# A change to a kernel

A Trainium2 kernel in raw Bass. Each change is traced through the code before it is run; then its result is given, and at the end why.

## The inputs

From the reference program:

~~~python
kernel_name = 'mk_decoder_preln_d1_seqx_r4_b41b0b'
~~~

The reference program's inputs, by name, type and shape:

~~~text
x: float32 [2, 512, 512]
ctx_2048: float32 [2, 1024, 512]
L0_attn_Wq: float32 [512, 512]
L0_attn_Wk: float32 [512, 512]
L0_attn_Wv: float32 [512, 512]
L0_attn_Wo: float32 [512, 512]
L0_attn_gamma: float32 [32]
L0_attn_beta: float32 [32]
L0_xattn_Wq: float32 [512, 512]
L0_xattn_bq: float32 [512]
L0_xattn_Wkv: float32 [512, 1024]
L0_xattn_bkv: float32 [1024]
L0_xattn_Wp: float32 [512, 512]
L0_xattn_bp: float32 [512]
L0_ffn_gate_w: float32 [8, 512]
L0_ffn_w1: float32 [8, 352, 512]
L0_ffn_w2: float32 [8, 352, 512]
L0_ffn_w3: float32 [8, 512, 352]
L0_ffn_sw1: float32 [704, 512]
L0_ffn_sw2: float32 [704, 512]
L0_ffn_sw3: float32 [512, 704]
~~~

## The kernel

This version passes the check below. Parts that the changes do not touch are left out, as marked.

~~~python
from contextlib import ExitStack
from math import log
import concourse.bass as bass
# ... lines 4 to 12 stand in the diff
ABSMAX = bass.bass_isa.ReduceOp.absmax
P = 128
B, S, C = 2, 512, 512
TOKENS = B * S
TT = TOKENS // P
H, D = 16, 32
CK = C // P
HG = C // P
GH = P // D
BT = S // P
KEYS = 2 * 1024
KT = KEYS // P
# ... lines 25 to 33 left out
def constants(nc, ctx):
    def sb(name, shape, dt):
        return ctx.enter_context(nc.sbuf_tensor(name, shape, dt))
# ... lines 37 to 41 left out
    made = ctx.enter_context(nc.semaphore("const_made"))
    with nc.Block(no_gpsimd_drain=True) as block:
        @block.gpsimd
        def _(pool):
            nc.gpsimd.memset(minus_half[:, :], -0.5)
            nc.gpsimd.memset(ident[:, :], 0.0).then_inc(made, 1)
            nc.gpsimd.memset(mask[:, :], 1.0).then_inc(made, 1)
            pool.wait_ge(made, 2)
            nc.gpsimd.affine_select(out=ident[:, :], in_=ident[:, :], compare_op=ALU.not_equal, fill=1.0, base=0,
                                    pattern=[[-1, P]], channel_multiplier=1).then_inc(made, 1)
            nc.gpsimd.affine_select(out=mask[:, :], in_=mask[:, :], compare_op=ALU.is_ge, fill=0.0, base=0,
                                    pattern=[[1, P]], channel_multiplier=-1).then_inc(made, 1)
            pool.wait_ge(made, 4)
            nc.gpsimd.tensor_copy(ident_bf[:, :], ident[:, :]).then_inc(made, 1)
            pool.wait_ge(made, 5)
# ... lines 57 to 61 left out
def self_attention(nc, x_dram, w_dram, gamma_dram, beta_dram, wkv_dram, wkv_in, stage, x_res, ident, mask, minus_half):
    with ExitStack() as ctx:
        def sb(name, shape, dt):
            return ctx.enter_context(nc.sbuf_tensor(name, shape, dt))
        def psum(name, shape, dt):
            return ctx.enter_context(nc.psum_tensor(name, shape, dt))
        def sem(name):
            return ctx.enter_context(nc.semaphore("sa_" + name))
        w_hi = sb("sa_w_hi", [P, 4, CK, C], F32R)
        w_lo = sb("sa_w_lo", [P, 4, CK, C], F32R)
        att = stage[:, :, :].rearrange("p (k h) n -> p k h n", k=BT)
        w_raw = att[:, :, :, :]
# ... lines 74 to 82 left out
        y = sb("sa_y", [P, 2, 2 * H, D], F32)
        sq = sb("sa_sq", [P, 2, 2 * H, D], F32)
        msum = sb("sa_msum", [P, 2, 2 * H], F32)
        vsum = sb("sa_vsum", [P, 2, 2 * H], F32)
        root = sb("sa_root", [P, 2, 2 * H], F32)
# ... lines 88 to 94 stand in the diff
        rec = sb("sa_rec", [P, S], F32)
        oT_hi = sb("sa_oT_hi", [P, HG, S], F32R)
        oT_lo = sb("sa_oT_lo", [P, HG, S], F32R)
        o32 = sb("sa_o32", [P, S], F32)
        tb = [psum(f"sa_tb{i}", [P, 512], F32) for i in range(2)]
        pj = [psum(f"sa_pj{i}", [P, 512], F32) for i in range(2)]
        sc = [psum(f"sa_sc{i}", [P, 512], F32) for i in range(GH)]
        nd = [(pj[0], pj[1]), (tb[0], tb[1])]
# ... lines 103 to 122 left out
        sq_ok = sem("sq_ok")
        vs_ok = sem("vs_ok")
        root_ok = sem("root_ok")
        n_ok = sem("n_ok")
# ... lines 127 to 133 stand in the diff
        av_ok = sem("av_ok")
        o32_ok = sem("o32_ok")
        ohi_ok = sem("ohi_ok")
        olo_ok = sem("olo_ok")
# ... lines 138 to 142 left out
        def _(sp):
            def load_x(b):
                sp.dma_start(x_res[:, BT * b:BT * (b + 1), :], x_tiles[:, BT * b:BT * (b + 1), :]).then_inc(x_in[b], 16)
            def load_w(m):
                sp.dma_start(w_raw[:, m, :, :], w_dram[m].rearrange("(k p) n -> p k n", p=P)).then_inc(w_in[m], 16)
            load_x(0)
            sp.dma_start(gam[:, :], gamma_dram.partition_broadcast(P)).then_inc(gb_in, 16)
            sp.dma_start(bet[:, :], beta_dram.partition_broadcast(P)).then_inc(gb_in, 16)
# ... lines 151 to 155 left out
            sp.wait_ge(av_ok, B * HG * BT)
            wkv = wkv_dram.rearrange("(k p) n -> p k n", p=P)
            for m in range(2):
                sp.dma_start(wkv_place(stage)[:, :, m * C:(m + 1) * C], wkv[:, :, m * C:(m + 1) * C]).then_inc(wkv_in[m], 16)
        @block.gpsimd
        def _(pool):
# ... lines 162 to 168 stand in the diff
                pool.tensor_tensor(rstd[:, tiles], ve[:, tiles], minus_half[:, 0:BT], ALU.pow).then_inc(rstd_ok, 1)
            power(0)
            pool.wait_ge(gb_in, 32)
            pool.wait_ge(w_in[1], 16)
# ... lines 173 to 184 left out
            with pool.Fori(0, B) as b:
                for hg in range(HG):
                    for kt in range(BT):
                        diag = att[:, kt, :, kt * P:(kt + 1) * P]
                        pool.wait_ge(att_ok, (b * HG * BT + hg * BT + kt + 1) * GH)
                        pool.tensor_tensor(diag, diag, mask[:, :].unsqueeze(1).broadcast_to([P, GH, P]),
# ... lines 191 to 197 stand in the diff
            def read_z(b, t):
                n = BT * b + t
                act.wait_ge(zT_ok, n + 1)
                nc.scalar.copy(row_halves(z_hi[:, t % 2, :, :].rearrange("p k n -> p (k n)"), CK),
                               row_halves(tb[turn_bank("z", t)][:, :], CK)).then_inc(zhi_ok, 1)
            def read_qkT(b, t):
                n = BT * b + t
                for i, (what, dst) in enumerate((("q", qT), ("k", kT))):
                    act.wait_ge(qkT_ok, 2 * n + i + 1)
                    nc.scalar.copy(dst[:, :, t * P:(t + 1) * P],
                                   row_halves(tb[turn_bank(what, t)][:, :], HG)).then_inc(qkT_read, 1)
            with act.Fori(0, B) as b:
                read_z(b, 0)
                for t in range(BT):
# ... lines 212 to 221 left out
                    nc.scalar.activation(root[:, t % 2, 0:H], vsum[:, t % 2, 0:H], ACT.Sqrt, bias=eps[:, 0:1])
                    nc.scalar.activation(root[:, t % 2, H:2 * H], vsum[:, t % 2, H:2 * H], ACT.Sqrt, bias=eps[:, 1:2],
                                         scale=1.0 / D).then_inc(root_ok, 1)
                read_qkT(b, BT - 1)
                act.wait_ge(w_split, 3)
                def high_out(hg):
                    act.wait_ge(o32_ok, b * HG + hg + 1)
                    nc.scalar.copy(oT_hi[:, hg, :], o32[:, :]).then_inc(ohi_ok, 1)
                for hg in range(HG):
                    for kt in range(BT):
                        if hg > 0:
                            act.wait_ge(av_ok, (b * HG + hg - 1) * BT + kt + 1)
                        for j in range(GH):
                            act.wait_ge(s_ok, ((b * HG + hg) * BT + kt) * GH + j + 1)
                            nc.scalar.activation(att[:, kt, j, kt * P:S], sc[j][:, kt * P:S],
                                                 ACT.Square).then_inc(att_ok, 1)
                    if hg > 0:
                        high_out(hg - 1)
                high_out(HG - 1)
        @block.vector
        def _(v_):
# ... lines 243 to 247 left out
            def statistics(b):
# ... lines 249 to 252 left out
                tiles = slice(BT * b, BT * (b + 1))
# ... lines 254 to 256 left out
            v_.wait_ge(w_in[0], 16)
            nc.vector.tensor_tensor(w_raw[:, 0, :, :], w_raw[:, 0, :, :],
                                    gam[:, :].unsqueeze(1).broadcast_to([P, CK, C]), ALU.mult).then_inc(gamma_q_ok, 1)
            statistics(1)
# ... lines 261 to 267 stand in the diff
                links[0] = 0
                base = head + b * LINKS
                def norm(t):
# ... lines 271 to 286 left out
                def variances(t):
                    n = BT * b + t
                    v_.wait_ge(qk_read, 2 * n + 2)
                    link(nc.vector.tensor_reduce(msum[:, t % 2, :], y[:, t % 2, :, :], AX_X, ALU.add), base)
                    nc.vector.scalar_tensor_tensor(out=y[:, t % 2, :, :],
                                                   in0=msum[:, t % 2, :].unsqueeze(2).broadcast_to([P, 2 * H, D]),
                                                   scalar=-1.0 / D, in1=y[:, t % 2, :, :],
                                                   op0=ALU.mult, op1=ALU.add).then_inc(c_ok, 1)
                    v_.wait_ge(sq_ok, n + 1)
                    nc.vector.tensor_reduce(vsum[:, t % 2, :], sq[:, t % 2, :, :], AX_X, ALU.add).then_inc(vs_ok, 1)
                def finish_features(t):
# ... lines 298 to 300 left out
                    nc.vector.tensor_tensor(y[:, t % 2, :, :], y[:, t % 2, :, :],
                                            rsq[:, t % 2, :].unsqueeze(2).broadcast_to([P, 2 * H, D]),
# ... lines 303 to 307 left out
                for t in range(BT):
# ... lines 309 to 313 left out
                        v_.wait_ge(qkT_ok, 2 * (BT * b + t - 1))
                    add_beta(t)
                    if t >= 1:
# ... lines 317 to 335 stand in the diff
                        v_.wait_ge(olo_ok, n)
                    nc.vector.tensor_tensor(o32[:, :], num[:, :], rec[:, :], ALU.mult).then_inc(o32_ok, 1)
                    v_.wait_ge(ohi_ok, n + 1)
                    nc.vector.tensor_tensor(oT_lo[:, hg, :], o32[:, :], oT_hi[:, hg, :].bitcast(F32),
# ... lines 340 to 347 left out
        def _(pe):
# ... lines 349 to 355 left out
            def bank_free(b, what, t):
                turn = PE_TURNS.index((what, t))
                if turn >= 2:
# ... lines 359 to 361 left out
                    else:
                        pe.wait_ge(qkT_read, 2 * (BT * b + t) + (what == "k") + 1)
# ... lines 364 to 371 left out
            def transpose_qk(b, t):
                n = BT * b + t
                pe.wait_ge(n_ok, n + 1)
                for i, what in enumerate("qk"):
                    bank_free(b, what, t)
                    for g in range(HG):
                        ins = nc.tensor.transpose(
                            tb[turn_bank(what, t)][:, g * P:(g + 1) * P],
# ... lines 380 to 386 stand in the diff
                    n = BT * b + t
                    if t + 1 < BT:
                        transpose_z(b, t + 1)
# ... lines 390 to 400 left out
                                lambda k: z_lo[:, t % 2, k, :], m, qkv_ok)
                    if t >= 1:
                        transpose_qk(b, t - 1)
# ... lines 404 to 433 stand in the diff
                            lambda k: oT_lo[:, k, t * P:(t + 1) * P], 3, out_ok, groups)
                pe.wait_ge(olo_ok, HG * (b + 1) - 1)
                for t in range(2):
                    output(t, range(HG - 1))
                pe.wait_ge(olo_ok, HG * (b + 1))
                for t in range(2):
                    output(t, [HG - 1])
                for t in range(2, BT):
                    pe.wait_ge(out_read, BT * b + t - 1)
                    output(t, range(HG))
# ... lines 444 to 449 left out
def at_least(n, first):
    return not isinstance(n, int) or n >= first
def wkv_place(stage):
    return stage[:, KT - 2 * CK:KT, :].rearrange("p (k m) c -> p k (m c)", k=CK)
# ... lines 454 to 461 left out
def context_keys_values(nc, ctxT_dram, wkv_in, wq_dram, wq_raw, wq_in, bkv_dram, k_parts, v_raw, v_top,
                        x_res, mv, rstd, minus_half, ident_bf):
    with ExitStack() as ctx:
        def sb(name, shape, dt):
            return ctx.enter_context(nc.sbuf_tensor(name, shape, dt))
        def psum(name, shape, dt):
            return ctx.enter_context(nc.psum_tensor(name, shape, dt))
        def sem(name):
            return ctx.enter_context(nc.semaphore("ck_" + name))
# ... lines 471 to 476 left out
        bias = sb("ck_bias", [P, 2 * C], F32)
        kf = sb("ck_kf", [P, H, D], F32)
        kint = sb("ck_kint", [P, 2, H, D], F32)
        kq = sb("ck_kq", [P, H, D], F32)
        rest = sb("ck_rest", [P, 2, H, D], F32)
        step = sb("ck_step", [P, 2, H], F32)
        rstep = sb("ck_rstep", [P, H], F32)
        parts = sb("ck_parts", [P, 2, H, 3, D], BF16)
# ... lines 485 to 488 left out
        kb = [psum(f"ck_kb{i}", [P, C], F32) for i in range(2)]
        vb = [psum(f"ck_vb{i}", [P, C], F32) for i in range(2)]
        tr = [psum(f"ck_tr{i}", [3 * D, H, P], BF16) for i in range(2)]
# ... lines 492 to 506 left out
        rest_ok = sem("rest_ok")
# ... lines 508 to 512 left out
        top_ok = sem("top_ok")
# ... lines 514 to 520 left out
        TURNS = KT // LOOP_TILES
        LAG = 4
        def tiles(engine, step_of):
# ... lines 524 to 528 left out
            for n in range(KT, KT + LAG):
# ... lines 530 to 533 left out
        def _(sp):
            def load(g, slot):
                sp.dma_start(raw[:, slot, :, :], ctxT[:, :, bass.ds(g * BLOCK_TILES * P, BLOCK_TILES * P)])\
# ... lines 537 to 539 left out
            sp.dma_start(bias[:, :], bkv_dram.partition_broadcast(P)).then_inc(b_in, 16)
            sp.dma_start(wq_raw, wq_dram.rearrange("(k p) n -> p k n", p=P)).then_inc(wq_in, 16)
            with sp.Fori(1, TURNS) as i:
                for slot in range(BLOCKS):
                    sp.wait_ge(clo_ok, (i - 1) * LOOP_TILES + (slot + 1) * BLOCK_TILES)
                    load(i * BLOCKS + slot, slot)
        @block.gpsimd
        def _(pool):
# ... lines 548 to 552 left out
            def step_of(t, n, turn):
                if there(n, KT):
                    if not (isinstance(n, int) and n == 0):
                        low_context(t, n)
                if there(n - 2, KT):
                    u = t % 2
                    pool.wait_ge(kint_ok, n - 1)
                    if at_least(n, 3):
                        pool.wait_ge(rest_ok, n - 2)
                    nc.gpsimd.tensor_tensor(kq[:, :, :], kint[:, u, :, :],
                                            step[:, u, :].unsqueeze(2).broadcast_to([P, H, D]), ALU.mult).then_inc(kq_ok, 1)
                    pool.wait_ge(hi_ok, n - 1)
                    if at_least(n, 4):
                        pool.wait_ge(lo_ok, n - 3)
                    nc.gpsimd.tensor_tensor(rest[:, u, :, :], kq[:, :, :], parts[:, u, :, 0, :],
                                            ALU.subtract).then_inc(rest_ok, 1)
# ... lines 569 to 572 left out
            pool.wait_ge(top_ok, TURNS)
# ... lines 574 to 577 left out
        def _(act):
# ... lines 579 to 584 left out
            def step_of(t, n, turn):
# ... lines 586 to 592 left out
                if there(n - 4, KT):
                    act.wait_ge(tr_ok, n - 3)
                    nc.scalar.copy(k_parts[0:3 * D, :, bass.ds((n - 4) * P, P)], tr[u][:, :, :]).then_inc(tr_read, 1)
                if there(n - 2, KT):
                    act.wait_ge(kq_ok, n - 1)
                    nc.scalar.copy(parts[:, u, :, 0, :], kq[:, :, :]).then_inc(hi_ok, 1)
                    act.wait_ge(rest_ok, n - 1)
                    nc.scalar.copy(parts[:, u, :, 1, :], rest[:, u, :, :]).then_inc(mid_ok, 1)
            tiles(act, step_of)
        @block.vector
        def _(v_):
# ... lines 604 to 606 left out
            def step_of(t, n, turn):
                u = t % 2
                if there(n, KT):
# ... lines 610 to 617 left out
                    nc.vector.tensor_tensor(kf[:, :, :], kb[u][:, :].rearrange("p (h d) -> p h d", h=H),
                                            bias[:, 0:C].rearrange("p (h d) -> p h d", h=H), ALU.add).then_inc(kf_ok, 1)
# ... lines 620 to 628 left out
                    if t == LOOP_TILES - 1 and not isinstance(n, int):
                        v_.wait_ge(top_ok, turn)
                    v_.wait_ge(v_ok, n + 1)
                    nc.vector.tensor_tensor(v_raw[:, bass.ds(n, 1), :].rearrange("p a c -> p (a c)"), vb[u][:, :],
                                            bias[:, C:2 * C], ALU.add).then_inc(vf_ok, 1)
# ... lines 634 to 641 left out
                if turn_done:
                    first = isinstance(n, int)
                    nc.vector.tensor_reduce((own_top if first else turn_top)[:, :],
                                            v_raw[:, bass.ds(n - t, LOOP_TILES), :].rearrange("p t c -> p c t"),
                                            AX_X, ALU.max, apply_absolute_value=True)\
                        .then_inc(top_ok if first else turn_ok, 1)
                    if not first:
                        v_.wait_ge(turn_ok, turn)
                        nc.vector.tensor_tensor(own_top[:, :], own_top[:, :], turn_top[:, :], ALU.max).then_inc(top_ok, 1)
            for m, made in enumerate((wklo_ok, wvlo_ok)):
                v_.wait_ge(whi_ok, m + 1)
                cols = slice(m * C, (m + 1) * C)
                nc.vector.tensor_tensor(w_lo[:, :, cols], w_raw[:, :, cols], w_hi[:, :, cols].bitcast(F32),
                                        ALU.subtract).then_inc(made, 1)
# ... lines 656 to 659 left out
        def _(pe):
            def step_of(t, n, turn):
                u = t % 2
                if there(n, KT):
                    pe.wait_ge(clo_ok, n + 1)
                    for out, m, read, made, lo_in in ((kb, 0, kf_ok, k_ok, wklo_ok), (vb, 1, vf_ok, v_ok, wvlo_ok)):
# ... lines 666 to 673 left out
                        ins.then_inc(made, 1)
# ... lines 675 to 685 left out
def cross_queries(nc, w_raw, w_in, bq_dram, x_res, mv, rstd, q_int, q_step, q_nstep, v_raw, v_int, v_step,
                  ident, ident_bf):
    scale = float(D) ** -0.5
    with ExitStack() as ctx:
        def sb(name, shape, dt):
            return ctx.enter_context(nc.sbuf_tensor(name, shape, dt))
        def psum(name, shape, dt):
            return ctx.enter_context(nc.psum_tensor(name, shape, dt))
        def sem(name):
            return ctx.enter_context(nc.semaphore("cq_" + name))
        w_hi = sb("cq_w_hi", [P, CK, C], F32R)
        w_lo = sb("cq_w_lo", [P, CK, C], F32R)
        bias = sb("cq_bias", [P, C], F32)
# ... lines 699 to 702 left out
        step = sb("cq_step", [P, H], F32)
        rstep = sb("cq_rstep", [P, H], F32)
        q1 = sb("cq_q1", [P, 2, H, D], BF16)
        q3 = sb("cq_q3", [P, 2, H, 3, D], BF16)
        v_rstep = sb("cq_v_rstep", [P, C], F32)
        tz = [psum(f"cq_tz{i}", [P, C], F32) for i in range(2)]
        pq = [psum(f"cq_pq{i}", [P, C], F32) for i in range(2)]
        tq = [psum(f"cq_tq{i}", [3 * D, H, P], BF16) for i in range(2)]
# ... lines 711 to 727 left out
        LAG = 3
        halves = (slice(0, CK // 2), slice(CK // 2, CK))
        V_TILES = KT // TT
        def tiles(engine, step_of):
# ... lines 732 to 736 left out
            for n in range(TT, TT + LAG):
                step_of(n % 2, n)
        @block.sync
        def _(sp):
            sp.dma_start(bias[:, :], bq_dram.partition_broadcast(P)).then_inc(b_in, 16)
# ... lines 742 to 751 left out
        def _(act):
# ... lines 753 to 755 left out
            def step_of(t, n):
                if there(n, TT):
                    act.wait_ge(zT_ok, n + 1)
                    if at_least(n, 2):
                        act.wait_ge(pq_ok, n - 1)
                    nc.scalar.copy(z_hi[:, t, :, :], row_halves(tz[t][:, :], CK)).then_inc(zhi_ok, 1)
                if there(n - 2, TT):
                    act.wait_ge(q1_ok, n - 1)
                    nc.scalar.copy(q3[:, t, :, :, :],
                                   q1[:, t, :, :].unsqueeze(2).broadcast_to([P, H, 3, D])).then_inc(q3_ok, 1)
                if there(n - 3, TT):
                    act.wait_ge(tq_ok, n - 2)
                    nc.scalar.copy(q_int[0:3 * D, bass.ds(n - 3, 1), :, :].rearrange("p a h n -> p (a h) n"),
# ... lines 769 to 771 left out
        def _(v_):
            def per_head(x):
                return x[:, :].unsqueeze(2).broadcast_to([P, H, D])
            LINKS = 4
            def norm(t, n):
                if at_least(n, 2):
# ... lines 778 to 780 left out
            def quantise(t, n):
# ... lines 782 to 787 left out
                nc.vector.tensor_tensor(qf[:, :, :], pq[t][:, :].rearrange("p (h d) -> p h d", h=H),
                                        bias[:, :].rearrange("p (h d) -> p h d", h=H), ALU.add).then_inc(qf_ok, 1)
                v_.wait_ge(qf_ok, n + 1)
                link(nc.vector.tensor_reduce(rstep[:, :], qf[:, :, :], AX_X, ALU.max, apply_absolute_value=True))
                link(nc.vector.tensor_scalar(step[:, :], rstep[:, :], 1.0 / QMAX, Q_FLOOR / scale, ALU.mult, ALU.max))
                nc.vector.tensor_scalar(q_step[:, n, :], step[:, :], scale, None, ALU.mult)
                nc.vector.tensor_scalar(q_nstep[:, n, :], step[:, :], -scale, None, ALU.mult)
                link(nc.vector.reciprocal(rstep[:, :], step[:, :]))
                link(nc.vector.tensor_tensor(qf[:, :, :], qf[:, :, :], per_head(rstep), ALU.mult))
                if at_least(n, 2):
# ... lines 798 to 802 left out
            def step_of(t, n):
# ... lines 804 to 811 left out
                first = isinstance(n, int) and n == 0
                if first:
# ... lines 814 to 821 left out
                if first:
# ... lines 823 to 829 left out
        def _(pe):
            def step_of(t, n):
                if there(n, TT):
                    pe.wait_ge(z_ok, n + 1)
                    if at_least(n, 2):
# ... lines 835 to 838 left out
                if there(n - 3, TT):
                    pe.wait_ge(q3_ok, n - 2)
                    if at_least(n, 5):
# ... lines 842 to 846 left out
                if there(n - 1, TT):
                    pe.wait_ge(zlo_ok, n)
                    if at_least(n, 3):
# ... lines 850 to 853 left out
                        for j, (a, w) in enumerate(((z_hi, w_hi), (z_lo, w_hi), (z_hi, w_lo))):
                            ins = nc.tensor.matmul(pq[1 - t][:, :], a[:, 1 - t, k, :], w[:, k, :],
                                                   start=(k == 0 and j == 0), stop=(k == CK - 1 and j == 2))
# ... lines 857 to 863 stand in the diff
            return ctx.enter_context(nc.sbuf_tensor(name, shape, dt))
        def psum(name, shape, dt):
# ... lines 866 to 893 stand in the diff
        dve_tile = sem("dve_tile")
        w_in = sem("w_in")
        whi_ok = sem("whi_ok")
# ... lines 897 to 903 stand in the diff
            with engine.Fori(0, TT - 1) as t:
                step(t, H - 1, t * H + H - 1)
                for h in range(H - 1):
                    step(t + 1, h, t * H + H + h)
            step(TT - 1, H - 1, UNITS - 1)
            for n in range(UNITS, UNITS + LAG):
                step(TT, n - UNITS, n)
        def exists(n):
            return not isinstance(n, int) or 0 <= n < UNITS
        def landings(t, h, back):
# ... lines 914 to 934 stand in the diff
            nc.gpsimd.tensor_copy(w_hi[:, :, :], w_raw).then_inc(whi_ok, 1)
# ... lines 936 to 953 stand in the diff
                if not exists(n):
                    return
                u = h % 2
                if h == 0:
                    if at_least(n, H):
                        keep_sums(t - 1, n)
                    nc.scalar.copy(step_now[:, :], q_step[:, t, :]).then_inc(act_tile, 1)
# ... lines 961 to 971 stand in the diff
        def _(v_):
            def step(t, h, n):
                u = h % 2
                if exists(n):
                    if h == 0:
                        if at_least(n, H):
# ... lines 978 to 992 stand in the diff
                    v_.wait_ge(av_ok, n - LAG)
                    nc.vector.tensor_copy(o_raw[:, t - 1, :], out[:, :]).then_inc(out_read, 1)
            units(v_, step)
            v_.wait_ge(av_ok, UNITS)
# ... lines 997 to 1025 stand in the diff
        def sb(name, shape, dt):
            return ctx.enter_context(nc.sbuf_tensor(name, shape, dt))
        def psum(name, shape, dt):
            return ctx.enter_context(nc.psum_tensor(name, shape, dt))
        def sem(name):
            return ctx.enter_context(nc.semaphore("co_" + name))
# ... lines 1032 to 1034 left out
        o = sb("co_o", [P, 2, H, D], F32)
        o_hi = sb("co_o_hi", [P, 2, CK, P], F32R)
        o_lo = sb("co_o_lo", [P, 2, CK, P], F32R)
        to = [psum(f"co_to{i}", [P, C], F32) for i in range(2)]
        po = [psum(f"co_po{i}", [P, C], F32) for i in range(2)]
# ... lines 1040 to 1065 left out
        def _(pool):
            def step_of(n, t):
                if n < TT:
# ... lines 1069 to 1071 left out
                    nc.gpsimd.tensor_tensor(x_res[:, n, :], x_res[:, n, :], bias[:, :], ALU.add).then_inc(xb_ok, 1)
# ... lines 1073 to 1077 left out
        def _(v_):
            nc.vector.tensor_reduce(p_step[:, :, :], z_sum[:, :, :, :], AX_X, ALU.add).then_inc(dve, 1)
# ... lines 1080 to 1084 left out
            def scale(n):
                if n >= 2:
                    v_.wait_ge(oT_ok, n - 1)
                nc.vector.tensor_tensor(o[:, n % 2, :, :], o_raw[:, n, :].rearrange("p (h d) -> p h d", h=H),
                                        p_step[:, n, :].unsqueeze(2).broadcast_to([P, H, D]), ALU.mult).then_inc(o1_ok, 1)
            def step_of(n, t):
                if n + 1 < TT:
                    scale(n + 1)
# ... lines 1093 to 1104 left out
            scale(0)
# ... lines 1106 to 1109 left out
        def _(pe):
            def step_of(n, t):
                if n < TT:
# ... lines 1113 to 1115 left out
                    for k in range(CK):
                        ins = nc.tensor.transpose(to[t][:, k * P:(k + 1) * P],
                                                  o[:, t, k * GH:(k + 1) * GH, :].rearrange("p h d -> p (h d)"), ident[:, :])
# ... lines 1119 to 1129 left out
def cross_attention(nc, wq, bq, ctxT, wkv_in, bkv, wp, bp, v_raw, x_res, mv, rstd, ident, minus_half, ident_bf):
    with ExitStack() as ctx:
        def sb(name, shape, dt):
            return ctx.enter_context(nc.sbuf_tensor(name, shape, dt))
        k_parts = sb("k_parts", [3 * D, H, KEYS], BF16)
        v_step = sb("v_step", [P, C], F32)
        v_int = sb("v_int", [P, KT, C], BF16)
# ... lines 1137 to 1139 left out
        context_keys_values(nc, ctxT, wkv_in, wq, wq_raw, wq_in, bkv, k_parts, v_raw, v_step, x_res, mv, rstd,
# ... lines 1141 to 1143 left out
        q_int = sb("q_int", [3 * D, TT, H, P], BF16)
        cross_queries(nc, wq_raw, wq_in, bq, x_res, mv, rstd, q_int, q_step, q_nstep, v_raw, v_int, v_step,
# ... lines 1146 to 1150 left out
        bias = sb("bias_p", [P, C], F32)
        z_sum = sb("z_sum", [P, TT, H, 2], F32)
        cross_scores(nc, k_parts, v_int, q_int, q_step, q_nstep, o_raw, z_sum, wp, bp, (w_raw, w_hi, w_lo, bias),
                     v_raw[:, TT + CK:KT, :])
        cross_output(nc, x_res, mv, rstd, o_raw, z_sum, v_step, w_hi, w_lo, bias, ident, minus_half)
# ... lines 1156 to 1163 left out
HALF_T = TOKENS // 2
LO_ROW = 32
def feed_forward(nc, gate_dram, rank_dram, w_dram, sel_dram, out_dram, x_res, mv, rstd, ident):
    with ExitStack() as ctx:
        def sb(name, shape, dt):
            return ctx.enter_context(nc.sbuf_tensor(name, shape, dt))
        def psum(name, shape, dt):
            return ctx.enter_context(nc.psum_tensor(name, shape, dt))
        def sem(name):
            return ctx.enter_context(nc.semaphore("ff_" + name))
# ... lines 1174 to 1199 left out
        h1 = [psum(f"ff_h1{i}", [P, HALF_T], F32) for i in range(2)]
        h2 = [psum(f"ff_h2{i}", [P, HALF_T], F32) for i in range(2)]
        pc = [psum(f"ff_pc{i}", [P, HALF_T], F32) for i in range(2)]
        py = [psum(f"ff_py{i}", [P, C], F32) for i in range(2)]
# ... lines 1204 to 1216 left out
        exp_ok = sem("exp_ok")
# ... lines 1218 to 1230 left out
        s_ok = sem("s_ok")
# ... lines 1232 to 1248 left out
        def last(p, j):
# ... lines 1250 to 1253 left out
        def _(sp):
            def turn(p, first_routed):
                for j in range(PAIR):
                    if before(p, j, PAIR):
                        sp.wait_ge(dlo_ok, PAIR * p + j + 1 - PAIR)
                    sp.dma_start(raw[:, j, :], w_dram[bass.ds(PAIR * p + j, 1), :, :].rearrange("a p n -> p (a n)"))\
                      .then_inc(w_in[j], 16)
                    if isinstance(p, int) and PAIR * p + j == 0:
                        sp.dma_start(g_raw[:, :, :], gate_dram.rearrange("(k p) e -> p k e", p=P)).then_inc(small_in, 16)
                        sp.dma_start(rank[:, :, :].rearrange("p t e -> p (t e)"),
                                     rank_dram.partition_broadcast(P)).then_inc(small_in, 16)
                        sp.dma_start(sel_raw[:, :], sel_dram).then_inc(small_in, 16)
            turns(sp, turn)
            for t in range(0, TT, 2):
                sp.wait_ge(y_read, TT * (2 * TURNS_F - 1) + t + 2)
                sp.dma_start(out_dram.rearrange("(t p) c -> p t c", p=P)[:, t:t + 2, :],
                             x_res[:, t:t + 2, :]).then_inc(stored, 16)
            sp.wait_ge(stored, 16 * (TT // 2))
        @block.scalar
        def _(act):
# ... lines 1274 to 1281 left out
            def turn(p, first_routed):
                for j in range(PAIR):
# ... lines 1284 to 1288 left out
                    if isinstance(p, int) and c == 2:
                        act.wait_ge(sub_ok, 1)
                        nc.scalar.activation(lg[:, :, :], lg[:, :, :], ACT.Exp).then_inc(exp_ok, 1)
# ... lines 1292 to 1299 left out
                    for b in range(2):
                        act.wait_ge(h1_ok, 2 * c + b + 1)
                        nc.scalar.activation(act_s[:, b, :], h1[b][:, :], ACT.Silu).then_inc(s_ok, 1)
# ... lines 1303 to 1341 left out
        def _(v_):
# ... lines 1343 to 1361 left out
            def route(stage):
# ... lines 1363 to 1366 left out
                if stage == 1:
                    v_.wait_ge(exp_ok, 1)
# ... lines 1369 to 1394 left out
            def turn(p, first_routed):
                for j in range(PAIR):
# ... lines 1397 to 1399 left out
                    for b in range(2):
                        v_.wait_ge(s_ok, 2 * c + b + 1)
# ... lines 1402 to 1423 left out
        def _(pe):
# ... lines 1425 to 1444 left out
            def hidden(p, j, routed):
                c = PAIR * p + j
                pe.wait_ge(ulo_ok, c + 1)
                for b in range(2):
# ... lines 1449 to 1453 left out
                    for m, (out, made) in enumerate(((h1, h1_ok), (h2, h2_ok))):
# ... lines 1455 to 1460 left out
                        ins.then_inc(made, 1)
# ... lines 1462 to 1499 left out
def decoder_layer(nc, x, ctxT, wq, wk, wv, wo, gamma, beta, cwq, cbq, cwkv, cbkv, cwp, cbp,
                  gate, rank, weights, sel, out):
    with ExitStack() as ctx:
# ... lines 1503 to 1506 left out
        with nc.sbuf_tensor("stage", [P, KT, C], F32) as stage:
# ... lines 1508 to 1511 left out
def _arrays(inputs):
# ... lines 1513 to 1527 left out
    def rows(routed, shared):
# ... lines 1529 to 1551 left out
~~~

## The check

Each version is built for the chip and then run in the instruction-level simulator with its race detector on. The run must end, and the outputs must be finite and agree with the reference within bounds. A version can fail by a data race, a semaphore race, a deadlock, NaN or inf, wrong values, a read of memory that it has not written, or a refusal by the build. The simulator fills memory that was never written with NaN and refuses most reads of bytes that still belong to an earlier tile.

## Change 1, to the kernel above

~~~diff
--- before.py
+++ after.py
@@ -4,9 +4,9 @@
 from concourse import mybir
 F32 = mybir.dt.float32
 F32R = mybir.dt.float32r
-F16 = mybir.dt.float16
 BF16 = mybir.dt.bfloat16
-I16 = mybir.dt.int16
+U8 = mybir.dt.uint8
+U16 = mybir.dt.uint16
 ALU = mybir.AluOpType
 ACT = mybir.ActivationFunctionType
 AX_X = mybir.AxisListType.X
@@ -88,7 +88,6 @@
         rsq = sb("sa_rsq", [P, 2, 2 * H], F32)
         qT = sb("sa_qT", [P, HG, S], F32)
         kT = sb("sa_kT", [P, HG, S], F32)
-        kz = sb("sa_kz", [P, 2, GH, S], F32)
         v = sb("sa_v", [P, BT, C], F32)
         ones = sb("sa_ones", [P, D], F32)
         eps = sb("sa_eps", [P, 2], F32)
@@ -127,7 +126,6 @@
         qkT_ok = sem("qkT_ok")
         qkT_read = sem("qkT_read")
         made_ok = sem("made_ok")
-        kz_ok = sem("kz_ok")
         s_ok = sem("s_ok")
         att_ok = sem("att_ok")
         masked = sem("masked")
@@ -162,7 +160,6 @@
             pool.memset(ones[:, :], 1.0).then_inc(made_ok, 1)
             pool.memset(eps[:, 0:1], ATT_EPS * D).then_inc(made_ok, 1)
             pool.memset(eps[:, 1:2], ATT_EPS).then_inc(made_ok, 1)
-            pool.memset(kz[:, :, :, :], 0.0).then_inc(made_ok, 1)
             def power(b):
                 pool.wait_ge(ve_ok, b + 1)
                 tiles = slice(BT * b, BT * (b + 1))
@@ -191,7 +188,7 @@
                                            ALU.mult).then_inc(masked, 1)
         @block.scalar
         def _(act):
-            act.wait_ge(made_ok, 4)
+            act.wait_ge(made_ok, 3)
             for m in range(3):
                 act.wait_ge(*((gamma_q_ok, 1), (gamma_k_ok, 1), (w_in[2], 16))[m])
                 nc.scalar.copy(w_hi[:, m, :, :], w_raw[:, m, :, :]).then_inc(w_hi_ok, 1)
@@ -261,7 +258,7 @@
             v_.wait_ge(w_hi_ok, 1)
             nc.vector.tensor_tensor(w_lo[:, 0, :, :], w_raw[:, 0, :, :], w_hi[:, 0, :, :].bitcast(F32),
                                     ALU.subtract).then_inc(lo_q_ok, 1)
-            v_.wait_ge(made_ok, 4)
+            v_.wait_ge(made_ok, 3)
             head = links[0]
             LINKS = 2 * BT + 2 * HG
             with v_.Fori(0, B) as b:
@@ -317,19 +314,10 @@
                         finish_features(t - 1)
                     variances(t)
                 finish_features(BT - 1)
-                def spread_k(hg):
-                    for j in range(GH):
-                        rows = slice(D * j, D * (j + 1))
-                        nc.vector.tensor_copy(kz[rows, hg % 2, j, :], kT[rows, hg, :]).then_inc(kz_ok, 1)
-                v_.wait_ge(qkT_read, 2 * BT * (b + 1))
-                spread_k(0)
-                spread_k(1)
                 for hg in range(HG):
                     num, den = nd[hg % 2]
                     n = HG * b + hg
                     v_.wait_ge(av_ok, BT * (n + 1))
-                    if hg + 2 < HG:
-                        spread_k(hg + 2)
                     link(nc.vector.tensor_scalar(rec[:, :], den[:, :], ATT_EPS, None, ALU.add), base)
                     link(nc.vector.reciprocal(rec[:, :], rec[:, :]), base)
                     if hg:
@@ -380,7 +368,7 @@
                             y[:, t % 2, i * H + g * GH:i * H + (g + 1) * GH, :].rearrange("p h d -> p (h d)"),
                             ident[:, :])
                     ins.then_inc(qkT_ok, 1)
-            pe.wait_ge(made_ok, 4)
+            pe.wait_ge(made_ok, 3)
             with pe.Fori(0, B) as b:
                 transpose_z(b, 0)
                 for t in range(BT):
@@ -404,30 +392,37 @@
                 transpose_qk(b, BT - 1)
                 pe.wait_ge(qkT_read, 2 * BT * (b + 1))
                 pe.wait_ge(v_read, BT * (b + 1))
+                def scores(hg, kt):
+                    for j in range(GH):
+                        rows = slice(D * j, D * (j + 1))
+                        if hg or kt:
+                            pe.wait_ge(att_ok, ((b * HG + hg) * BT + kt - 1) * GH + j + 1)
+                        nc.tensor.matmul(sc[j][:, kt * P:S], kT[rows, hg, kt * P:(kt + 1) * P],
+                                         qT[rows, hg, kt * P:S], start=True, stop=True,
+                                         tile_position=(D * j, 0)).then_inc(s_ok, 1)
+                def values(hg, kt):
+                    num, den = nd[hg % 2]
+                    pe.wait_ge(masked, (b * HG + hg) * BT + kt + 1)
+                    for j in range(GH):
+                        rows = slice(D * j, D * (j + 1))
+                        nc.tensor.matmul(num[rows, kt * P:S], v[:, kt, (hg * GH + j) * D:(hg * GH + j + 1) * D],
+                                         att[:, kt, j, kt * P:S], start=(kt == 0), stop=(kt == BT - 1))
+                    for j in range(GH):
+                        rows = slice(D * j, D * (j + 1))
+                        ins = nc.tensor.matmul(den[rows, kt * P:S], ones[:, :],
+                                               att[:, kt, j, kt * P:S], start=(kt == 0), stop=(kt == BT - 1))
+                        if j == GH - 1:
+                            ins.then_inc(av_ok, 1)
+                scores(0, 0)
                 for hg in range(HG):
-                    for kt in range(BT):
-                        for j in range(GH):
-                            if kt == 0:
-                                pe.wait_ge(kz_ok, (b * HG + hg) * GH + j + 1)
-                            if hg or kt:
-                                pe.wait_ge(att_ok, ((b * HG + hg) * BT + kt - 1) * GH + j + 1)
-                            nc.tensor.matmul(sc[j][:, kt * P:S], kz[:, hg % 2, j, kt * P:(kt + 1) * P],
-                                             qT[:, hg, kt * P:S], start=True, stop=True).then_inc(s_ok, 1)
-                    num, den = nd[hg % 2]
                     if hg >= 2:
                         pe.wait_ge(o32_ok, HG * b + hg - 1)
                     for kt in range(BT):
-                        pe.wait_ge(masked, (b * HG + hg) * BT + kt + 1)
-                        for j in range(GH):
-                            rows = slice(D * j, D * (j + 1))
-                            nc.tensor.matmul(num[rows, kt * P:S], v[:, kt, (hg * GH + j) * D:(hg * GH + j + 1) * D],
-                                             att[:, kt, j, kt * P:S], start=(kt == 0), stop=(kt == BT - 1))
-                        for j in range(GH):
-                            rows = slice(D * j, D * (j + 1))
-                            ins = nc.tensor.matmul(den[rows, kt * P:S], ones[:, :],
-                                                   att[:, kt, j, kt * P:S], start=(kt == 0), stop=(kt == BT - 1))
-                            if j == GH - 1:
-                                ins.then_inc(av_ok, 1)
+                        if kt + 1 < BT:
+                            scores(hg, kt + 1)
+                        elif hg + 1 < HG:
+                            scores(hg + 1, 0)
+                        values(hg, kt)
                 pe.wait_ge(w_split, 3)
                 def output(t, groups):
                     project(pj[t % 2][:, :], lambda k: oT_hi[:, k, t * P:(t + 1) * P],
@@ -857,7 +852,7 @@
                     ins.then_inc(pq_ok, 1)
             tiles(pe, step_of)
 PT_SLOTS = 4
-LEAD = 512
+PAIR_W = 1024
 def cross_scores(nc, k_parts, v_int, q_int, q_step, q_nstep, o_raw, z_sum, wp_dram, bp_dram, wp, spare):
     with ExitStack() as ctx:
         def sb(name, shape, dt):
@@ -866,28 +861,28 @@
             return ctx.enter_context(nc.psum_tensor(name, shape, dt))
         def sem(name):
             return ctx.enter_context(nc.semaphore("cs_" + name))
-        p_int = sb("cs_p_int", [P, PT_SLOTS, KEYS], I16)
+        p8 = sb("cs_p8", [P, PT_SLOTS, PAIR_W, 2], U8)
+        pairT = sb("cs_pairT", [P, PT_SLOTS, KT // 2, P], U16)
         pT_own = sb("cs_pT", [P, 2, KT, P], BF16)
         pT_spare = spare.rearrange("p t c -> p (t c)").bitcast(BF16).rearrange("p (u k n) -> p u k n", u=2, k=KT)
         pT = [pT_own[:, 0, :, :], pT_own[:, 1, :, :], pT_spare[:, 0, :, :], pT_spare[:, 1, :, :]]
-        top = sb("cs_top", [P, 2, 2], F32)
+        top = sb("cs_top", [P, 2, 3], F32)
         top1 = sb("cs_top1", [P, 2], F32)
         step_now = sb("cs_step_now", [P, H], F32)
         nstep_now = sb("cs_nstep_now", [P, H], F32)
         z_now = sb("cs_z_now", [P, H, 2], F32)
         bias = sb("cs_bias", [P, 2], F32)
-        lead = psum("cs_lead", [P, LEAD], F32)
-        rest = [psum(f"cs_rest{i}", [P, KEYS - LEAD], F32) for i in range(2)]
+        seen = psum("cs_seen", [P, 3 * 512], F32)
+        used = [psum(f"cs_used{i}", [P, PAIR_W], F32) for i in range(2)]
         out = psum("cs_out0", [P, C], F32)
-        lead_ok = sem("lead_ok")
-        rest_ok = sem("rest_ok")
+        seen_in = sem("seen_in")
         max_ok = sem("max_ok")
+        use_in = [sem(f"use_in{i}") for i in range(2)]
+        exp_ok = [sem(f"exp_ok{i}") for i in range(2)]
         top_ok = sem("top_ok")
         bias_ok = sem("bias_ok")
-        elead_ok = sem("elead_ok")
-        erest_ok = sem("erest_ok")
+        pairT_in = [sem(f"pairT_in{i}") for i in range(PT_SLOTS)]
         cast_ok = sem("cast_ok")
-        pT_in = [sem(f"pT_in{i}") for i in range(PT_SLOTS)]
         av_ok = sem("av_ok")
         out_read = sem("out_read")
         act_tile = sem("act_tile")
@@ -897,7 +892,7 @@
         wlo_ok = sem("wlo_ok")
         block = ctx.enter_context(nc.Block(no_gpsimd_drain=True))
         UNITS = TT * H
-        LAG = 3
+        LAG = 4
         def units(engine, step):
             for h in range(H - 1):
                 step(0, h, h)
@@ -914,21 +909,24 @@
             turns = (t * H + h - back - (h - back) % PT_SLOTS) // PT_SLOTS if isinstance(t, int) else \
                 t * (H // PT_SLOTS) + (h - back) // PT_SLOTS
             return 16 * (turns + 1)
+        def pair_of(h):
+            return seen[:, 0:PAIR_W] if h % 2 == 0 else seen[:, 512:512 + PAIR_W]
+        def third_of(h):
+            return seen[:, 1024:1536] if h % 2 == 0 else seen[:, 0:512]
+        def fourth_of(h):
+            return seen[:, 0:512] if h % 2 == 0 else seen[:, 1024:1536]
         w_raw, w_hi, w_lo, bias_p = wp
         @block.sync
         def _(sp):
             sp.dma_start(w_raw, wp_dram.rearrange("(k p) n -> p k n", p=P)).then_inc(w_in, 16)
             sp.dma_start(bias_p[:, :], bp_dram.partition_broadcast(P)).then_inc(w_in, 16)
-            def step(t, h, n):
-                if not exists(n):
-                    return
-                u = h % PT_SLOTS
-                sp.wait_ge(cast_ok, n + 1)
-                if at_least(n, PT_SLOTS):
-                    sp.wait_ge(av_ok, n - PT_SLOTS + 1)
-                sp.dma_start_transpose(pT[u], p_int[:, u, :].bitcast(BF16)).then_inc(pT_in[u], 16)
             for n in range(UNITS):
-                step(n // H, n % H, n)
+                u = n % PT_SLOTS
+                sp.wait_ge(exp_ok[1], n + 1)
+                if n >= PT_SLOTS:
+                    sp.wait_ge(cast_ok, n - PT_SLOTS + 1)
+                sp.dma_start_transpose(pairT[:, u, :, :], p8[:, u, :, :].rearrange("p k e -> p (k e)").bitcast(U16)) \
+                    .then_inc(pairT_in[u], 16)
         @block.gpsimd
         def _(pool):
             pool.wait_ge(w_in, 32)
@@ -936,18 +934,17 @@
             pool.wait_ge(whi_ok, 1)
             nc.gpsimd.tensor_tensor(w_lo[:, :, :], w_raw, w_hi[:, :, :].bitcast(F32), ALU.subtract).then_inc(wlo_ok, 1)
             pool.wait_ge(wlo_ok, 1)
-            def step(t, h, n):
-                if not exists(n):
-                    return
-                u = h % PT_SLOTS
-                pool.wait_ge(erest_ok, n + 1)
-                nc.gpsimd.tensor_copy(p_int[:, u, :].bitcast(BF16), p_int[:, u, :]).then_inc(cast_ok, 1)
             for n in range(UNITS):
-                step(n // H, n % H, n)
+                u = n % PT_SLOTS
+                pool.wait_ge(pairT_in[u], 16 * (n // PT_SLOTS + 1))
+                if n >= PT_SLOTS:
+                    pool.wait_ge(av_ok, n - PT_SLOTS + 1)
+                both = pairT[:, u, :, :].rearrange("p j q -> p (j q)").bitcast(U8).rearrange("p (n e) -> p e n", e=2)
+                nc.gpsimd.tensor_copy(pT[u].rearrange("p (e j) q -> p e (j q)", e=2), both).then_inc(cast_ok, 1)
         @block.scalar
         def _(act):
             def keep_sums(t, n):
-                act.wait_ge(erest_ok, n)
+                act.wait_ge(exp_ok[1], n)
                 nc.scalar.copy(z_sum[:, t, :, :], z_now[:, :, :]).then_inc(act_tile, 1)
                 act.wait_ge(act_tile, 2 * t + 2)
             def step(t, h, n):
@@ -961,11 +958,12 @@
                     act.wait_ge(act_tile, 2 * t + 1)
                 act.wait_ge(bias_ok, n + 1)
                 if at_least(n, PT_SLOTS):
-                    act.wait_ge(pT_in[h % PT_SLOTS], landings(t, h, PT_SLOTS))
-                nc.scalar.activation(p_int[:, h % PT_SLOTS, 0:LEAD], lead[:, :], ACT.Exp, bias=bias[:, u:u + 1],
-                                     scale=step_now[:, h:h + 1], accum_out=z_now[:, h, 0:1]).then_inc(elead_ok, 1)
-                nc.scalar.activation(p_int[:, h % PT_SLOTS, LEAD:KEYS], rest[u][:, :], ACT.Exp, bias=bias[:, u:u + 1],
-                                     scale=step_now[:, h:h + 1], accum_out=z_now[:, h, 1:2]).then_inc(erest_ok, 1)
+                    act.wait_ge(pairT_in[h % PT_SLOTS], landings(t, h, PT_SLOTS))
+                for half in range(2):
+                    act.wait_ge(use_in[half], n + 1)
+                    nc.scalar.activation(p8[:, h % PT_SLOTS, :, half], used[half][:, :], ACT.Exp, bias=bias[:, u:u + 1],
+                                         scale=step_now[:, h:h + 1],
+                                         accum_out=z_now[:, h, half:half + 1]).then_inc(exp_ok[half], 1)
             units(act, step)
             keep_sums(TT - 1, UNITS)
         @block.vector
@@ -978,15 +976,17 @@
                             v_.wait_ge(bias_ok, n)
                         nc.vector.tensor_copy(nstep_now[:, :], q_nstep[:, t, :]).then_inc(dve_tile, 1)
                         v_.wait_ge(dve_tile, t + 1)
-                    v_.wait_ge(rest_ok, n + 1)
-                    nc.vector.tensor_reduce(top[:, u, 0:1], rest[u][:, :], AX_X, ALU.max).then_inc(max_ok, 1)
-                    v_.wait_ge(lead_ok, n + 1)
-                    nc.vector.tensor_reduce(top[:, u, 1:2], lead[:, :], AX_X, ALU.max).then_inc(max_ok, 1)
-                    v_.wait_ge(max_ok, 2 * n + 2)
-                    nc.vector.tensor_tensor(top1[:, u:u + 1], top[:, u, 0:1], top[:, u, 1:2], ALU.max).then_inc(top_ok, 1)
+                    v_.wait_ge(seen_in, 3 * n + 1)
+                    nc.vector.tensor_reduce(top[:, u, 0:1], pair_of(h), AX_X, ALU.max).then_inc(max_ok, 1)
+                    v_.wait_ge(seen_in, 3 * n + 2)
+                    nc.vector.tensor_reduce(top[:, u, 1:2], third_of(h), AX_X, ALU.max).then_inc(max_ok, 1)
+                    v_.wait_ge(seen_in, 3 * n + 3)
+                    nc.vector.tensor_reduce(top[:, u, 2:3], fourth_of(h), AX_X, ALU.max).then_inc(max_ok, 1)
+                    v_.wait_ge(max_ok, 3 * n + 3)
+                    nc.vector.tensor_reduce(top1[:, u:u + 1], top[:, u, :], AX_X, ALU.max).then_inc(top_ok, 1)
                     v_.wait_ge(top_ok, n + 1)
                     if at_least(n, 2):
-                        v_.wait_ge(erest_ok, n - 1)
+                        v_.wait_ge(exp_ok[1], n - 1)
                     nc.vector.tensor_scalar(bias[:, u:u + 1], top1[:, u:u + 1], nstep_now[:, h:h + 1], LN_PMAX,
                                             ALU.mult, ALU.add).then_inc(bias_ok, 1)
                 if h == LAG and at_least(n, H):
@@ -997,29 +997,47 @@
             nc.vector.tensor_copy(o_raw[:, TT - 1, :], out[:, :]).then_inc(out_read, 1)
         @block.tensor
         def _(pe):
-            def scores(t, h, s, first, last, made):
-                for key in range(first, last, 512):
-                    ins = nc.tensor.matmul(s[:, key - first:key - first + 512], q_int[0:3 * D, t, h, :],
-                                           k_parts[0:3 * D, h, key:key + 512], start=True, stop=True)
-                ins.then_inc(made, 1)
+            def scores(s, t, h, key):
+                return nc.tensor.matmul(s, q_int[0:3 * D, t, h, :], k_parts[0:3 * D, h, key:key + 512],
+                                        start=True, stop=True)
+            def next_unit(t, h):
+                return (t, h + 1) if h + 1 < H else (t + 1, 0)
             def step(t, h, n):
                 if exists(n):
-                    if at_least(n, 2):
-                        pe.wait_ge(erest_ok, n - 1)
-                    scores(t, h, rest[h % 2], LEAD, KEYS, rest_ok)
+                    more = exists(n + 1)
+                    t1, h1 = next_unit(t, h)
+                    pe.wait_ge(max_ok, 3 * n + 1)
+                    scores(fourth_of(h), t, h, 1536).then_inc(seen_in, 1)
+                    if more:
+                        scores(seen[:, 512:1024], t1, h1, 0)
                     if at_least(n, 1):
-                        pe.wait_ge(elead_ok, n)
-                    scores(t, h, lead, 0, LEAD, lead_ok)
+                        pe.wait_ge(exp_ok[0], n)
+                    for c in range(2):
+                        ins = scores(used[0][:, c * 512:(c + 1) * 512], t, h, c * 512)
+                    ins.then_inc(use_in[0], 1)
+                    if more:
+                        pe.wait_ge(max_ok, 3 * n + 2)
+                        scores(third_of(h), t1, h1, 512).then_inc(seen_in, 1)
+                        pe.wait_ge(max_ok, 3 * n + 3)
+                        scores(third_of(h1), t1, h1, 1024).then_inc(seen_in, 1)
+                    if at_least(n, 1):
+                        pe.wait_ge(exp_ok[1], n)
+                    for c in range(2):
+                        ins = scores(used[1][:, c * 512:(c + 1) * 512], t, h, 1024 + c * 512)
+                    ins.then_inc(use_in[1], 1)
                 if at_least(n, LAG):
                     head = (h - LAG) % H
                     u = head % PT_SLOTS
-                    pe.wait_ge(pT_in[u], landings(t, h, LAG))
+                    pe.wait_ge(cast_ok, n - LAG + 1)
                     if head == 0 and at_least(n, H):
                         pe.wait_ge(out_read, t)
                     for k in range(KT):
                         ins = nc.tensor.matmul(out[:, head * D:(head + 1) * D], pT[u][:, k, :],
                                                v_int[:, k, head * D:(head + 1) * D], start=(k == 0), stop=(k == KT - 1))
                     ins.then_inc(av_ok, 1)
+            scores(seen[:, 512:1024], 0, 0, 0)
+            scores(seen[:, 0:512], 0, 0, 512).then_inc(seen_in, 1)
+            scores(seen[:, 1024:1536], 0, 0, 1024).then_inc(seen_in, 1)
             units(pe, step)
 def cross_output(nc, x_res, mv, rstd, o_raw, z_sum, v_step, w_hi, w_lo, bias, ident, minus_half):
     with ExitStack() as ctx:
~~~

### Trace

1. Hunks in order.
- Header: `F16` and `I16` go; `U8` and `U16` come.
- Self-attention: `kz`, `kz_ok`, its memset and `spread_k` go; the three `made_ok` waits go from 4 to 3.
- PE attention: `scores` and `values`, pipelined one `kt` ahead; `sc[j]`, `nd`, `s_ok`, `att_ok`, `av_ok`, `o32_ok`, `tile_position=(D * j, 0)`.
- Cross scores, declarations: `p8`, `pairT`, `top` of 3, PSUM `seen`, `used`; semaphores `seen_in`, `use_in`, `exp_ok`, `pairT_in`; `LAG` goes from 3 to 4.
- SP transposes 16-bit pairs; Pool widens u8 to bf16; ACT writes interleaved bytes; DVE takes three maxima; PE computes scores twice.

2. `made_ok`. The remaining increments are `ones`, `eps[:, 0:1]` and `eps[:, 1:2]`: three. ACT, DVE and PE wait for 3. No printed wait for 4 remains.

3. Row-tiled scores. `kT[rows, hg, ...]` and `qT[rows, hg, ...]` both start at partition 32j, and the tile position names row 32j, column 0. K is 32, M is 128, and N is 512-128kt, at most one bank. The Trainium skill's TensorE page requires the tile position to match the operands' start partitions, and it does. Could two row tiles hit one bank? Row tile j writes only `sc[j]`, a bank of its own. The old zero padding added only zeros, so the sum over 32 rows has the same value.

4. Who orders the bytes of `kT`? ACT writes them, and PE holds `pe.wait_ge(qkT_read, 2 * BT * (b + 1))` before `scores(0, 0)`. For the next b, ACT rewrites `kT` after `qkT_ok`, which PE raises on transposes that follow the scores in program order; matmuls complete in that order. DVE loses its own `qkT_read` wait. It no longer touches `kT`, and its first attention action waits for `av_ok`, which PE raises after all q/k transposes, so reuse of `y` stays covered.

5. Pipelined attention, first trips. `scores(0,0)` has no wait at b=0 and gives `s_ok` 1..4. `scores(0,1)` waits for `att_ok` 1..4, so each `sc[j]` has been read. `values(0,0)` waits for `masked` 1. At hg=0, kt=3, `scores(1,0)` waits for `att_ok` 13..16, then `values(0,3)` follows. ACT for (1,0) waits for `av_ok` 1, already issued. No cycle there.

6. Does the moved `o32_ok` wait hang? At hg=2, `scores(2,0)` has been issued; the wait is `o32_ok` 1, needing `av_ok` 4. At hg=3 it is `o32_ok` 2, which needs `olo` of hg 0, hence `high_out(0)`, which ACT runs after att (1,3). The scores for that were issued long before. Scores touch only `sc`, while the wait guards `num` and `den`, and its position still precedes the first write of those banks. At b=1, hg=kt=0 no `att_ok` wait stands, but PE passed the last `masked` of b=0, and Pool raised that after all four `att_ok`. Closed.

7. Cross-score PSUM: `seen` is 3 banks, `used` 2 x 2, `out` 1: eight. In SBUF, `p_int` took 4x2048x2 = 16384 bytes; `p8` takes 8192 and `pairT` 4x8x128x2 = 8192. `top` grows by 8 bytes. Growth is negligible.

8. `seen` rotation. Prologue: key 0 into bank 1, key 512 into bank 0 (`seen_in` 1), key 1024 into bank 2 (2). Unit 0's pair is banks 0-1 and its third is bank 2. Step 0: `max_ok` 1, then key 1536 into bank 0 (3), and unit 1 key 0 into bank 1, both already reduced. `max_ok` 2, then unit 1 key 512 into `third_of(0)`, bank 2 (4). `max_ok` 3, then unit 1 key 1024 into `third_of(1)`, bank 0 (5). Unit 1's pair is banks 1-2 and its third bank 0. Step 1: fourth into bank 2 after `max_ok` 4 (6), unit 2 key 0 into bank 1, key 512 into bank 0 after 5 (7), key 1024 into bank 2 after 6 (8). That restores unit 0's layout, and DVE's 3n+1, 3n+2, 3n+3 match. No bank is written while DVE still reads it.

9. Does the write without an increment, bank 1, reach DVE in time? The next increment of the pair comes from a later matmul on the same queue, and matmuls complete in program order. Closed.

10. Loop ends. In the Fori the last unit is n=126, whose next is (7,15). `step(TT - 1, H - 1, UNITS - 1)` has `exists(128)` false, so `more` is false. Tail steps 128..131 run value products for heads 12..15 and wait for `cast_ok` 125..128. DVE at h=4 waits for `av_ok` 16t, raised by PE at step 16t+3; PE at step 16t+4 waits for `out_read` t only after issuing that unit's scores, and DVE needs no more than those. No cycle.

11. `used`. PE waits for `exp_ok[half]` at n, the read of unit n-1, and writes two banks; `ins.then_inc(use_in[half], 1)` sits on the second. ACT waits for n+1. The bias of n-1 depends on maxima already finished by step n, so ACT can progress. Closed.

12. Slot ring. ACT at n=4 waits for `pairT_in[0]` 16, meaning the transpose has read `p8` slot 0. `landings` for t=1, h=0 gives turn 3, so 64, the fourth landing, n=12. SP at n waits for `exp_ok[1]` n+1, and for `cast_ok` n-3 before refilling `pairT`. Pool waits for the landing and for `av_ok` n-3 before overwriting `pT`. PE at step n waits for `cast_ok` n-3, unit n-4. Every dependence points to an earlier unit or to an earlier stage of the same unit. Can two DMAs mix on one `pairT_in`? DMA n+4 is issued only after cast n, hence after landing n. Each count is fed by one transfer.

13. Byte layout. `p8[:, slot, k, half]` holds key 1024*half+k, so u16 word k pairs keys k and 1024+k. The transpose gives `pairT[p, j, q]` for word 128j+p of query q. The u8 view (e, n=128j+q) goes to tile 8e+j, key 1024e+128j+p = 128(8e+j)+p. That is `v_int`'s order. Both sides are 128 x 2 x 1024 elements, and Pool touches SBUF only.

14. Is the u16 transpose legal? The DMA page wants a 2-byte dtype, naming bf16 and fp16; SP is HWDGE, 128 partitions is a multiple of 16, and the destination is SBUF. The element size fits; u16 itself is not named, which leaves a small build risk.

15. Does exp fit u8? The peak is exp(LN_PMAX), whose definition is left out. The old integers were cast to bf16, exact only up to 256, which suggests a peak near 255; at 256 a u8 would overflow. This stays a residual risk of wrong values and cannot be decided from printed lines.

16. DVE scratch: `max_ok` 3n+3 orders the three reductions before the read of `top`, `top_ok` orders `top1`, and `exp_ok[1]` n-1 guards `bias[:, u]`. `keep_sums` waits for `exp_ok[1]`, after `exp_ok[0]` on the same FIFO queue. The two sums per head fill `z_sum`'s last dimension of 2.

17. Weighing: no certain fault was found. The residual risks are the u8 range first, then the dtype of the transpose. The riskiest new access is the rotating write of `seen`, closed by `pe.wait_ge(max_ok, 3 * n + 1)` and its two successors. The forecast is a pass.

Verdict before the run: it passes the check (chance of passing: 84 in 100).

### Result

The version passed the check. It also gave the right result on a Trainium2 chip.

## Why change 1 passed

A near version produced NaN or inf:

~~~text
NonfiniteError: cs_p8 has 1 nan elements, 0.000762939453125%
~~~

From that version to this one (the hunks that bear on the fault; 5 others are left out):

~~~diff
--- before.py
+++ after.py
@@ -7,4 +7,5 @@
 BF16 = mybir.dt.bfloat16
 U8 = mybir.dt.uint8
+U16 = mybir.dt.uint16
 ALU = mybir.AluOpType
 ACT = mybir.ActivationFunctionType
@@ -862,5 +863,5 @@
             return ctx.enter_context(nc.semaphore("cs_" + name))
         p8 = sb("cs_p8", [P, PT_SLOTS, PAIR_W, 2], U8)
-        pairT = sb("cs_pairT", [P, PT_SLOTS, KT // 2, P], BF16)
+        pairT = sb("cs_pairT", [P, PT_SLOTS, KT // 2, P], U16)
         pT_own = sb("cs_pT", [P, 2, KT, P], BF16)
         pT_spare = spare.rearrange("p t c -> p (t c)").bitcast(BF16).rearrange("p (u k n) -> p u k n", u=2, k=KT)
@@ -929,5 +926,5 @@
                 if n >= PT_SLOTS:
                     sp.wait_ge(cast_ok, n - PT_SLOTS + 1)
-                sp.dma_start_transpose(pairT[:, u, :, :], p8[:, u, :, :].rearrange("p k e -> p (k e)").bitcast(BF16)) \
+                sp.dma_start_transpose(pairT[:, u, :, :], p8[:, u, :, :].rearrange("p k e -> p (k e)").bitcast(U16)) \
                     .then_inc(pairT_in[u], 16)
         @block.gpsimd
~~~

The easiest place to break was the transpose's dtype. `p8` interleaves two unsigned bytes: key k is the low byte and key 1024+k the high byte of each 16-bit word. These bytes are quantised exponentials, not floats. The passing line views them with `.bitcast(U16)`, and `pairT` is U16 as well, so every bit pattern is a plain integer; Pool then reads the bytes back as U8.

The near version views the same bytes as BF16. A bf16 word is NaN when its exponent bits are all ones and its mantissa is not zero: high byte 127 or 255 with low byte 129 to 255. The message reports one such element in `cs_p8`, and 0.000762939453125% is 1/131072, exactly the 128 x 1024 words of one slot. So the view is likely the source operand of one `sp.dma_start_transpose`.

The deciding rule, that the simulator tests a float-typed operand for non-finite values, comes from the message. The 5 other hunks between the two versions are not printed, so what they change cannot be checked here. The `seen` rotation is sound by its waits: 3n+1, 3n+2 and 3n+3 precede each overwrite. A transpose that only moves 2-byte words should be harmless on a chip under either view; the near version there is not run.

The trace in hindsight. The forecast was right. Steps 8, 12 and 13 carry it: the rotation of `seen`, the slot ring and the byte order all recount correctly. Step 14 reached the sensitive line but asked only whether u16 is legal; it did not ask what byte pairs mean under a float view, which is the risk the near version met. The result settles the accepted dtype, and settles step 15's u8 range for these inputs only, since `LN_PMAX` is in left-out lines and "suggests a peak near 255" was a guess.

To carry over. When a change packs integer bytes into wider words for a DMA transpose, check that the moved view has an integer dtype: under a bf16 view, some byte pairs are NaN patterns and the simulator reports them.
